# A change to a kernel

A Trainium2 kernel in Tile for eight cores. Each change is traced through the code before it is run; then its result is given, and at the end why.

## The inputs

From the reference program:

~~~python
kernel_name = 'mk_flamingo_gated_d1_seqx_r8_1472a2'
~~~

The reference program's inputs, by name, type and shape, before any split over the cores:

~~~text
x: bfloat16 [4, 256, 256]
ctx_2048: bfloat16 [4, 1601, 256]
g_xattn: bfloat16 [1]
g_ffn: bfloat16 [1]
L0_xattn_Wq: bfloat16 [256, 256]
L0_xattn_bq: bfloat16 [256]
L0_xattn_Wkv: bfloat16 [256, 512]
L0_xattn_bkv: bfloat16 [512]
L0_xattn_Wp: bfloat16 [256, 256]
L0_xattn_bp: bfloat16 [256]
L0_ffn_router_w: bfloat16 [64, 256]
L0_ffn_gate_up_proj: bfloat16 [64, 128, 256]
L0_ffn_down_proj: bfloat16 [64, 256, 64]
L0_ffn_shared_gate_w: bfloat16 [64, 256]
L0_ffn_shared_up_w: bfloat16 [64, 256]
L0_ffn_shared_down_w: bfloat16 [256, 64]
L0_ffn_shared_expert_gate_w: bfloat16 [1, 256]
~~~

## The kernel

This version passes the check below. Parts that the changes do not touch are left out, as marked.

~~~python
import math
import concourse.bass as bass
import concourse.tile as tile
from concourse import mybir
f32 = mybir.dt.float32
bf16 = mybir.dt.bfloat16
f16 = mybir.dt.float16
ALU = mybir.AluOpType
ACT = mybir.ActivationFunctionType
AX = mybir.AxisListType
PSUM = bass.MemoryType.PSUM
AXES = ("core_a", "core_b", "hbm")
RG = [list(range(8))]
NK = 6404
NCH = 51
QB = 256
NQB = 4
# ... lines 18 to 23 stand in the diff
        "L0_xattn_bq": (AXES,),
        "L0_ffn_gate_up_proj": (AXES, None, None),
        "L0_ffn_down_proj": (AXES, None, None),
    }
def rg_of(c):
    if c < 48:
        return c % 4, c // 4
    return 0, 12 + (c - 48)
def kernel(tc, ins, outs):
    nc = tc.nc
    out = outs[0]
    x = ins["x"][:, :, :].flatten_outer_dims()
    ctx = ins["ctx_2048"][:, :, :].flatten_outer_dims()
    from contextlib import ExitStack
    with ExitStack() as es:
        cp = es.enter_context(tc.tile_pool(name="const", bufs=1))
        wk = es.enter_context(tc.tile_pool(name="work", bufs=2))
        ep = es.enter_context(tc.tile_pool(name="ep", bufs=3))
        pp = es.enter_context(tc.tile_pool(name="ps", bufs=1, space=PSUM))
        def ps_mx2(shape=(128, 1024), dt=f32):
            return pp.tile(list(shape), dt, tag="mx2", name="mx2")
        def ps_mx1(shape=(128, 512), dt=f32):
            return pp.tile(list(shape), dt, tag="mx1", name="mx1")
        def ps_st2(shape=(128, 1024), dt=f32):
            return pp.tile(list(shape), dt, tag="st2", name="st2")
        def ps_st1(shape=(128, 512), dt=f32):
            return pp.tile(list(shape), dt, tag="st1", name="st1")
        def ps_acc(shape=(128, 512), dt=f32):
            return pp.tile(list(shape), dt, tag="acc", name="acc")
        def ps_misc(shape=(128, 512), dt=f32):
            return pp.tile(list(shape), dt, tag="misc", name="misc")
        pid = nc.sync.partition_id()
        x_nat = cp.tile([128, 8, 256], bf16, name="x_nat")
        nc.sync.dma_start(out=x_nat[:], in_=x.rearrange("(t p) c -> p t c", p=128))
        wq = cp.tile([128, 2, 32], bf16, name="wq")
        nc.scalar.dma_start(out=wq[:], in_=ins["L0_xattn_Wq"][:, :].rearrange("(k p) n -> p k n", p=128))
        wkv = cp.tile([128, 2, 2, 32], bf16, name="wkv")
        wkv_src = ins["L0_xattn_Wkv"][:, :].rearrange("(k p) n -> p k n", p=128)
        nc.sync.dma_start(out=wkv[:, :, 0, :], in_=wkv_src[:, :, bass.ds(pid * 32, 32)])
        nc.sync.dma_start(out=wkv[:, :, 1, :], in_=wkv_src[:, :, bass.ds(pid * 32 + 256, 32)])
        bias_kv = cp.tile([1, 2, 32], bf16, name="bias_kv")
        bkv_src = ins["L0_xattn_bkv"][:].unsqueeze(0)
        nc.sync.dma_start(out=bias_kv[:, 0, :], in_=bkv_src[:, bass.ds(pid * 32, 32)])
        nc.sync.dma_start(out=bias_kv[:, 1, :], in_=bkv_src[:, bass.ds(pid * 32 + 256, 32)])
        bias_q = cp.tile([1, 32], bf16, name="bias_q")
        nc.scalar.dma_start(out=bias_q[:], in_=ins["L0_xattn_bq"][:].unsqueeze(0))
        cxs = []
        ctx_main = ctx[0:6400, :].rearrange("(p c) f -> p c f", p=128)
        for b in range(7):
            lo, hi = b * 8, min(b * 8 + 8, 50)
            cxp = wk.tile([128, 8, 256], bf16, name="cxp", bufs=4)
            nc.sync.dma_start(out=cxp[:, 0:hi - lo, :], in_=ctx_main[:, lo:hi, :])
            cxs.append(cxp)
        cx4 = cp.tile([128, 256], bf16, name="cx4")
        nc.gpsimd.memset(cx4[:], 0.0)
        nc.sync.dma_start(out=cx4[0:4, :], in_=ctx[6400:6404, :])
        gts = cp.tile([128, 2, 1], bf16, name="gts")
        nc.scalar.dma_start(out=gts[:, 0, :], in_=ins["g_xattn"][:].unsqueeze(0).partition_broadcast(128) if False else ins["g_xattn"][:].unsqueeze(0).to_broadcast([128, 1]))
        nc.scalar.dma_start(out=gts[:, 1, :], in_=ins["g_ffn"][:].unsqueeze(0).to_broadcast([128, 1]))
        wp = cp.tile([32, 8, 256], bf16, name="wp")
# ... lines 84 to 91 stand in the diff
            for e in range(2):
                for gu in range(2):
                    nc.scalar.dma_start(out=gun[e * 64:(e + 1) * 64, gu, p, :], in_=gu_src[2 * p + e, gu * 64:(gu + 1) * 64, :])
        dn = cp.tile([128, 2, 8, 64], bf16, name="dn")
        for k in range(2):
            nc.scalar.dma_start(out=dn[:, k], in_=ins["L0_ffn_down_proj"][:, k * 128:(k + 1) * 128, :].rearrange("e p i -> p e i"))
        rwn = cp.tile([65, 256], bf16, name="rwn")
        nc.scalar.dma_start(out=rwn[0:64, :], in_=ins["L0_ffn_router_w"][:, :])
        nc.scalar.dma_start(out=rwn[64:65, :], in_=ins["L0_ffn_shared_expert_gate_w"][:, :])
        sgun = cp.tile([128, 256], bf16, name="sgun")
        nc.scalar.dma_start(out=sgun[0:64, :], in_=ins["L0_ffn_shared_gate_w"][:, :])
        nc.scalar.dma_start(out=sgun[64:128, :], in_=ins["L0_ffn_shared_up_w"][:, :])
        sdn = cp.tile([128, 2, 64], bf16, name="sdn")
        nc.scalar.dma_start(out=sdn[:], in_=ins["L0_ffn_shared_down_w"][:, :].rearrange("(k p) i -> p k i", p=128))
        identf = cp.tile([128, 128], f32, name="identf")
        nc.gpsimd.memset(identf[:], 1.0)
        nc.gpsimd.affine_select(out=identf[:], in_=identf[:], compare_op=ALU.is_equal, fill=0.0, base=0, pattern=[[-1, 128]], channel_multiplier=1)
        identb = cp.tile([128, 128], bf16, name="identb")
        nc.gpsimd.tensor_copy(identb[:], identf[:])
        identh = cp.tile([128, 128], f16, name="identh")
        nc.gpsimd.tensor_copy(identh[:], identf[:])
        onesb = cp.tile([128, 128], bf16, name="onesb")
        nc.gpsimd.memset(onesb[:], 1.0)
        onesh = cp.tile([128, 32], f16, name="onesh")
        nc.gpsimd.memset(onesh[:], 1.0)
        ones4 = cp.tile([1, 128], bf16, name="ones4")
        nc.gpsimd.memset(ones4[:], 0.0)
        nc.gpsimd.memset(ones4[:, 0:4], 1.0)
        sel = cp.tile([128, 2, 32], f32, name="sel")
        nc.gpsimd.memset(sel[:], 0.0)
        for h in range(2):
            for j in range(4):
                nc.gpsimd.tensor_copy(sel[32 * j:32 * j + 32, h, 16 * h:16 * h + 16], identf[32 * j:32 * j + 32, 32 * j + 16 * h:32 * j + 16 * h + 16])
        esel = cp.tile([64, 4096], bf16, name="esel")
        nc.gpsimd.memset(esel[:], 1.0)
        nc.gpsimd.affine_select(out=esel[:], in_=esel[:], compare_op=ALU.is_ge, fill=0.0, base=0, pattern=[[1, 4096]], channel_multiplier=-64)
        nc.gpsimd.affine_select(out=esel[:], in_=esel[:], compare_op=ALU.is_ge, fill=0.0, base=63, pattern=[[-1, 4096]], channel_multiplier=64)
        c1024 = cp.tile([128, 1], f16, name="c1024")
        nc.gpsimd.memset(c1024[:], 1024.0)
        c127 = cp.tile([128, 1], f32, name="c127")
        nc.gpsimd.memset(c127[:], -0.5)
        tg = cp.tile([128, 2], f32, name="tg")
        nc.scalar.activation(tg[:].unsqueeze(2), gts[:], ACT.Tanh)
        xT = cp.tile([128, 8, 2, 128], bf16, name="xT")
        for g in range(2):
            pt = ps_st2((128, 1024), bf16)
            for t4 in range(4):
                for k in range(2):
                    nc.tensor.transpose(pt[:, (t4 * 2 + k) * 128:(t4 * 2 + k + 1) * 128], x_nat[:, g * 4 + t4, k * 128:(k + 1) * 128], identb[:])
            nc.scalar.copy(xT[:, g * 4:(g + 1) * 4, :, :].rearrange("p t k n -> p (t k n)"), pt[:])
        st6 = cp.tile([128, 8, 6], f32, name="st6")
        mv = cp.tile([128, 8, 2], f32, name="mv")
        for t in range(8):
            nc.vector.bn_stats(st6[:, t, :], x_nat[:, t, :])
        for t in range(8):
            nc.vector.bn_aggr(mv[:, t, :], st6[:, t, :])
        ve = cp.tile([128, 8], f32, name="ve")
        nc.vector.tensor_scalar(out=ve[:], in0=mv[:, :, 1], scalar1=1e-5, scalar2=None, op0=ALU.add)
        rstd = cp.tile([128, 8], f32, name="rstd")
        nc.gpsimd.tensor_tensor(out=rstd[:], in0=ve[:], in1=c127[:].to_broadcast([128, 8]), op=ALU.pow)
        rs4 = cp.tile([128, 8], f32, name="rs4")
        nc.vector.tensor_scalar(out=rs4[:], in0=rstd[:], scalar1=0.25, scalar2=None, op0=ALU.mult)
        pq = ps_acc((128, 512))
        for t in range(8):
            for k in range(2):
                nc.tensor.matmul(pq[:, t * 32:(t + 1) * 32], lhsT=xT[:, t, k, :], rhs=wq[:, k, :], start=(k == 0), stop=(k == 1))
        for k in range(2):
            nc.tensor.matmul(pq[:, 256:288], lhsT=onesb[:], rhs=wq[:, k, :], start=(k == 0), stop=(k == 1))
        nc.tensor.matmul(pq[:, 288:320], lhsT=onesb[0:1, :], rhs=bias_q[:], start=True, stop=True)
        cb = cp.tile([128, 64], f32, name="cb")
        nc.scalar.copy(cb[:], pq[:, 256:320])
        q0 = wk.tile([128, 8, 32], f32, name="q0")
        nc.vector.tensor_tensor(out=q0[:], in0=cb[:, 0:32].unsqueeze(1).to_broadcast([128, 8, 32]), in1=mv[:, :, 0:1].to_broadcast([128, 8, 32]), op=ALU.mult)
        nc.vector.tensor_tensor(out=q0[:], in0=pq[:, 0:256].rearrange("p (t n) -> p t n", t=8), in1=q0[:], op=ALU.subtract)
        nc.vector.tensor_tensor(out=q0[:], in0=q0[:], in1=rs4[:].unsqueeze(2).to_broadcast([128, 8, 32]), op=ALU.mult)
        nc.vector.scalar_tensor_tensor(out=q0[:], in0=cb[:, 32:64].unsqueeze(1).to_broadcast([128, 8, 32]), scalar=0.25, in1=q0[:], op0=ALU.mult, op1=ALU.add)
        def quant(dst, src, dims, tagp):
            sh = [128] + dims
            mxv = wk.tile(sh, f32, name=tagp + "m")
            nc.vector.tensor_reduce(out=mxv[:], in_=src, axis=AX.X, op=ALU.max, apply_absolute_value=True)
            sc = wk.tile(sh, f32, name=tagp + "s")
            nc.vector.tensor_scalar(out=sc[:], in0=mxv[:], scalar1=1.0 / 127.0, scalar2=1e-8, op0=ALU.mult, op1=ALU.max)
            rc = wk.tile(sh, f32, name=tagp + "r")
            nc.vector.reciprocal(rc[:], sc[:])
            t1 = wk.tile(sh + [16], f32, name=tagp + "t")
            nc.vector.tensor_tensor(out=t1[:], in0=src, in1=rc[:].unsqueeze(len(sh)).to_broadcast(sh + [16]), op=ALU.mult)
            nc.vector.tensor_scalar(out=t1[:], in0=t1[:], scalar1=MAGIC, scalar2=-MAGIC, op0=ALU.add, op1=ALU.add)
            nc.vector.tensor_scalar(out=t1[:], in0=t1[:], scalar1=-127.0, scalar2=127.0, op0=ALU.max, op1=ALU.min)
            nc.vector.tensor_tensor(out=dst, in0=t1[:], in1=sc[:].unsqueeze(len(sh)).to_broadcast(sh + [16]), op=ALU.mult)
        qaug = cp.tile([128, 8, 2, 4, 32], f16, name="qaug")
        nc.gpsimd.memset(qaug[:], 0.0)
        nc.gpsimd.memset(qaug[:, :, :, :, 18:19], 1.0)
        quant(qaug[:].rearrange("p t h r c -> p (t h) r c")[:, :, 0, 0:16], q0[:].rearrange("p t (h d) -> p (t h) d", h=2), [16], "qq")
        for r in range(1, 4):
            nc.gpsimd.tensor_copy(qaug[:].rearrange("p t h r c -> p (t h) r c")[:, :, r, 0:16], qaug[:].rearrange("p t h r c -> p (t h) r c")[:, :, 0, 0:16])
        QT1 = [cp.tile([128, 1024], f16, name=f"QT1_{h}") for h in range(2)]
        QT2 = [cp.tile([128, 1024], f16, name=f"QT2_{h}") for h in range(2)]
        def qtranspose(dst, pst, t, h):
            nc.tensor.transpose(pst, qaug[:, t, h, :, :].rearrange("p r c -> p (r c)"), identh[:])
        for h in range(2):
            pt = ps_st2((128, 1024), f16)
            for t in range(8):
                qtranspose(None, pt[:, t * 128:(t + 1) * 128], t, h)
            nc.scalar.copy(QT1[h][:], pt[:])
        kaug = cp.tile([128, 2, NCH, 32], f16, name="kaug")
# ... lines 197 to 201 left out
        KT = [cp.tile([128, 1920], f16, name=f"KT{h}") for h in range(2)]
        for b in range(7):
            c0, c1 = b * 8, min(b * 8 + 8, NCH)
            nb = c1 - c0
            pkv = ps_mx1((128, 8, 2, 32))
            cxT = wk.tile([128, 8, 2, 128], bf16, name="cxT")
            for g0 in range(0, nb, 4):
                g1 = min(g0 + 4, nb)
                pt = ps_st2((128, 4, 2, 128), bf16)
                for c in range(g0, g1):
                    cc = c0 + c
                    src = cxs[cc // 8][:, cc % 8, :] if cc < 50 else cx4[:]
                    for k in range(2):
                        nc.tensor.transpose(pt[:, c - g0, k, :], src[:, k * 128:(k + 1) * 128], identb[:])
                if (g0 // 4) % 2 == 0:
                    nc.scalar.copy(cxT[:, g0:g1], pt[:, 0:g1 - g0])
                else:
                    nc.vector.tensor_copy(cxT[:, g0:g1], pt[:, 0:g1 - g0])
            for c in range(nb):
                bl = ones4 if c0 + c == 50 else onesb
                nc.tensor.matmul(pkv[:, c], lhsT=bl[0:1, :], rhs=bias_kv[:], start=True, stop=False)
                for k in range(2):
                    nc.tensor.matmul(pkv[:, c], lhsT=cxT[:, c, k, :], rhs=wkv[:, k], start=False, stop=(k == 1))
            nc.scalar.copy(vraw[:, c0:c1, :], pkv[:, 0:nb, 1, :])
            kf = wk.tile([128, 2, 8, 16], f32, name="kf")
            nc.scalar.copy(kf[:, :, 0:nb, :], pkv[:, 0:nb, 0, :].rearrange("p c (h d) -> p h c d", h=2))
            quant(kaug[:, :, c0:c1, 0:16], kf[:, :, 0:nb, :], [2, nb], f"kq{nb}")
        for h in range(2):
            for g in range(2):
                pt = ps_st1((128, 6, 128), f16)
                for i in range(6):
                    c = (g * 6 + i) * 4
                    nc.tensor.transpose(pt[:, i, :], kaug[:, h, c:c + 4, :].rearrange("p c n -> p (c n)"), identh[:])
                nc.scalar.copy(KT[h][:, g * 768:(g + 1) * 768], pt[:].rearrange("p i n -> p (i n)"))
            pt = ps_st1((32, 3, 128), f16)
            for i in range(3):
                nc.tensor.transpose(pt[:, i, :], kaug[:, h, 48 + i, :], identh[:])
            nc.scalar.copy(KT[h][0:32, 1536:1920], pt[:].rearrange("p i n -> p (i n)"))
        vm = cp.tile([128, 32], f32, name="vm")
        nc.vector.tensor_reduce(out=vm[:], in_=vraw[:].rearrange("p c n -> p n c"), axis=AX.X, op=ALU.max, apply_absolute_value=True)
        pv = ps_misc((128, 512))
        nc.tensor.transpose(pv[0:32, 0:128], vm[:], identf[:])
        vmx = cp.tile([32, 1], f32, name="vmx")
        nc.vector.tensor_reduce(out=vmx[:], in_=pv[0:32, 0:128], axis=AX.X, op=ALU.max)
        sv = cp.tile([32, 1], f32, name="sv")
        nc.vector.tensor_scalar(out=sv[:], in0=vmx[:], scalar1=1.0 / 127.0, scalar2=1e-8, op0=ALU.mult, op1=ALU.max)
        rv = cp.tile([32, 1], f32, name="rv")
        nc.vector.reciprocal(rv[:], sv[:])
        rvb = cp.tile([32, 128], f32, name="rvb")
        nc.vector.tensor_scalar(out=rvb[:], in0=identf[0:32, :], scalar1=0.0, scalar2=rv[:], op0=ALU.mult, op1=ALU.add)
        nc.tensor.matmul(pv[:, 128:160], lhsT=rvb[:], rhs=identf[0:32, 0:32], start=True, stop=True)
        rvv = cp.tile([128, 32], f32, name="rvv")
        nc.vector.tensor_copy(rvv[:], pv[:, 128:160])
        nc.gpsimd.tensor_tensor(out=vraw[:], in0=vraw[:], in1=rvv[:].unsqueeze(1).to_broadcast([128, NCH, 32]), op=ALU.mult)
        nc.vector.tensor_scalar(out=vraw[:], in0=vraw[:], scalar1=MAGIC, scalar2=-MAGIC, op0=ALU.add, op1=ALU.add)
        vi = cp.tile([128, NCH, 32], f16, name="vi")
        nc.vector.tensor_scalar(out=vi[:], in0=vraw[:], scalar1=-127.0, scalar2=127.0, op0=ALU.max, op1=ALU.min)
        for c in range(NCH):
            nc.tensor.matmul(pv[0:32, 160:161], lhsT=vi[:, c, :], rhs=c1024[:], start=(c == 0), stop=(c == NCH - 1))
        corr = cp.tile([32, 1], f32, name="corr")
        nc.vector.tensor_copy(corr[:], pv[0:32, 160:161])
        wsend = cp.tile([128, 3072], bf16, name="wsend")
        wall = cp.tile([128, 8, 3072], bf16, name="wall")
        for gu in range(2):
            pt = ps_st2((128, 2, 4, 128), bf16)
            for k in range(2):
                for p in range(4):
                    nc.tensor.transpose(pt[:, k, p, :], gun[:, gu, p, k * 128:(k + 1) * 128], identb[:])
            nc.scalar.copy(wsend[:, gu * 1024:(gu + 1) * 1024], pt[:].rearrange("p k q n -> p (k q n)"))
        pt = ps_st2((128, 4, 2, 128), bf16)
        for p in range(4):
            for k in range(2):
                nc.tensor.transpose(pt[:, p, k, :], dn[:, k, 2 * p:2 * p + 2, :].rearrange("p e i -> p (e i)"), identb[:])
        nc.scalar.copy(wsend[:, 2048:3072], pt[:].rearrange("p q k n -> p (q k n)"))
        with tc.collective(replica_groups=RG, shared_outs=[wall[:]], sems=1) as cc:
            inc = cc.remote_dma_broadcast_einops(wall[:], wsend[:], remote_sem=cc.sems[0], repeat="R p f -> S p R f")
            cc.wait_inc(cc.sems[0], inc, acquire=[wall[:]])
        rwT = cp.tile([128, 2, 65], f32, name="rwT")
        sgT = cp.tile([128, 2, 128], bf16, name="sgT")
        sdT = cp.tile([64, 256], bf16, name="sdT")
        pt = ps_misc((128, 1024), bf16)
        for k in range(2):
            nc.tensor.transpose(pt[:, k * 66:k * 66 + 65], rwn[:, k * 128:(k + 1) * 128], identb[0:65, 0:65])
            nc.tensor.transpose(pt[:, 256 + k * 128:256 + (k + 1) * 128], sgun[:, k * 128:(k + 1) * 128], identb[:])
            nc.tensor.transpose(pt[0:64, 512 + k * 128:512 + (k + 1) * 128], sdn[:, k, :], identb[:])
# ... lines 287 to 471 stand in the diff
~~~

## The check

Each version is built for the chip and then run in the instruction-level simulator with its race detector on. The run must end, and the outputs must be finite and agree with the reference within bounds. A version can fail by a data race, a semaphore race, a deadlock, NaN or inf, wrong values, a read of memory that it has not written, or a refusal by the build. The simulator fills memory that was never written with NaN and refuses most reads of bytes that still belong to an earlier tile. Tile gives a tile its slot at its first write; tiles of one tag take their slots in the order in which the code first writes them, while other ready work may be reordered; a deadlock over slots is found when the kernel is built. The race detector takes semaphore waits and drains, with what follows from them, as order. Queue order serves between TensorE's matmuls and transposes, except in the row-tile case below; on another engine it does not order a compute instruction's write after an earlier compute instruction's read, whatever the distance. It also counts as data races, when nothing orders them, two engines on one PSUM bank and 32-partition quadrant, reads included; two matmuls from different row tiles of one tiling mode into one bank and quadrant; and two Pool instructions in which different Q7 cores both read or both write the same 16 partitions, the cores being counted from each operand's start partition. A wait on an engine's compute instruction covers its earlier compute instructions. Most reads of SBUF or PSUM bytes last written under another tensor's name are refused, padding included.

## Change 1, to the kernel above

~~~diff
--- before.py
+++ after.py
@@ -18,6 +18,7 @@
 MAGIC = 12582912.0
 LN255 = math.log(255.0)
 PAD = -30000.0
+TAILS = [(0, 96), (768, 32)]
 def input_shard_spec():
     return {
         "L0_xattn_Wq": (None, AXES),
@@ -84,8 +85,11 @@
         nc.scalar.dma_start(out=wp[:], in_=ins["L0_xattn_Wp"][:, :].rearrange("(r p) f -> p r f", p=32))
         bp = cp.tile([1, 256], bf16, name="bp")
         nc.scalar.dma_start(out=bp[:], in_=ins["L0_xattn_bp"][:].unsqueeze(0))
-        xmine = cp.tile([128, 256], bf16, name="xmine")
-        nc.sync.dma_start(out=xmine[:], in_=x[bass.ds(pid * 128, 128), :])
+        xmine = []
+        for gi, (tok0, n) in enumerate(TAILS):
+            xm = cp.tile([n, 256], bf16, name=f"xmine{gi}")
+            nc.sync.dma_start(out=xm[:], in_=x[bass.ds(pid * n + tok0, n), :])
+            xmine.append(xm)
         gu_src = ins["L0_ffn_gate_up_proj"][:, :, :]
         gun = cp.tile([128, 2, 4, 256], bf16, name="gun")
         for p in range(4):
@@ -287,185 +291,275 @@
         nc.scalar.copy(rwT[:], pt[:, 0:132].rearrange("p (k n) -> p k n", k=2)[:, :, 0:65])
         nc.scalar.copy(sgT[:].rearrange("p k n -> p (k n)"), pt[:, 256:512])
         nc.scalar.copy(sdT[:], pt[0:64, 512:768])
-        pay = cp.tile([32, 1024], bf16, name="pay")
+        pay = [cp.tile([32, 8 * n], bf16, name=f"pay{gi}") for gi, (_, n) in enumerate(TAILS)]
         pmax = cp.tile([128, 2, 8, 9], f32, name="pmax")
         nm = cp.tile([128, 2, 8], f32, name="nm")
-        def pass1(qb, h):
+        units = [(qb, h) for qb in range(NQB) for h in range(2)]
+        def p1_steps(qb, h):
+            steps = []
+            lt = lambda j, t: QT1[h][32 * j:32 * j + 16, t * 128:(t + 1) * 128]
+            kt = lambda j, a, b: KT[h][32 * j:32 * j + 16, a:b]
             for t in (2 * qb, 2 * qb + 1):
-                lt = lambda j: QT1[h][32 * j:32 * j + 16, t * 128:(t + 1) * 128]
-                kt = lambda j, a, b: KT[h][32 * j:32 * j + 16, a:b]
                 for g in range(4):
-                    two = ps_mx2()
-                    one = ps_mx1()
-                    for s in range(3):
-                        b = 3 * g + s
-                        j, blk = b % 4, b // 4
-                        dst = two[:, s * 512:(s + 1) * 512] if s < 2 else one[:]
-                        nc.tensor.matmul(dst, lhsT=lt(j), rhs=kt(j, blk * 512, (blk + 1) * 512), start=True, stop=True)
-                    nc.vector.tensor_reduce(out=pmax[:, h, t, 2 * g:2 * g + 1], in_=two[:], axis=AX.X, op=ALU.max)
-                    nc.vector.tensor_reduce(out=pmax[:, h, t, 2 * g + 1:2 * g + 2], in_=one[:], axis=AX.X, op=ALU.max)
+                    st = {}
+                    def f2(t=t, g=g, st=st):
+                        st["two"] = two = ps_mx2()
+                        for q in range(2):
+                            b = 3 * g + q
+                            j, blk = (b + 2) % 4, b // 4
+                            nc.tensor.matmul(two[:, q * 512:(q + 1) * 512], lhsT=lt(j, t), rhs=kt(j, blk * 512, (blk + 1) * 512), start=True, stop=True)
+                        nc.vector.tensor_reduce(out=pmax[:, h, t, 2 * g:2 * g + 1], in_=two[:], axis=AX.X, op=ALU.max)
+                    def f1(t=t, g=g, st=st):
+                        one = ps_mx1()
+                        b = 3 * g + 2
+                        j, blk = (b + 2) % 4, b // 4
+                        nc.tensor.matmul(one[:], lhsT=lt(j, t), rhs=kt(j, blk * 512, (blk + 1) * 512), start=True, stop=True)
+                        nc.vector.tensor_reduce(out=pmax[:, h, t, 2 * g + 1:2 * g + 2], in_=one[:], axis=AX.X, op=ALU.max)
+                    steps.append((f2, f1))
+            def r2():
+                t = 2 * qb
+                two = ps_mx2()
+                nc.tensor.matmul(two[:, 0:260], lhsT=lt(0, t), rhs=kt(0, 1536, 1796), start=True, stop=True)
+                nc.vector.tensor_reduce(out=pmax[:, h, t, 8:9], in_=two[:, 0:260], axis=AX.X, op=ALU.max)
+            def r1():
+                t = 2 * qb + 1
                 one = ps_mx1()
-                nc.tensor.matmul(one[:, 0:260], lhsT=lt(0), rhs=kt(0, 1536, 1796), start=True, stop=True)
+                nc.tensor.matmul(one[:, 0:260], lhsT=lt(0, t), rhs=kt(0, 1536, 1796), start=True, stop=True)
                 nc.vector.tensor_reduce(out=pmax[:, h, t, 8:9], in_=one[:, 0:260], axis=AX.X, op=ALU.max)
-            ts = slice(2 * qb, 2 * qb + 2)
-            nc.vector.tensor_reduce(out=nm[:, h, ts], in_=pmax[:, h, ts, :], axis=AX.X, op=ALU.max, negate=True)
-            nb4 = nm[:, h, ts].unsqueeze(2).to_broadcast([128, 2, 4])
-            nc.vector.tensor_scalar(out=qaug[:, ts, h, :, 16], in0=nb4, scalar1=LN255, scalar2=None, op0=ALU.add)
-            nc.vector.scalar_tensor_tensor(out=qaug[:, ts, h, :, 17], in0=nb4, scalar=LN255, in1=qaug[:, ts, h, :, 16], op0=ALU.add, op1=ALU.subtract)
+                ts = slice(2 * qb, 2 * qb + 2)
+                nc.vector.tensor_reduce(out=nm[:, h, ts], in_=pmax[:, h, ts, :], axis=AX.X, op=ALU.max, negate=True)
+                nb4 = nm[:, h, ts].unsqueeze(2).to_broadcast([128, 2, 4])
+                nc.vector.tensor_scalar(out=qaug[:, ts, h, :, 16], in0=nb4, scalar1=LN255, scalar2=None, op0=ALU.add)
+                nc.vector.scalar_tensor_tensor(out=qaug[:, ts, h, :, 17], in0=nb4, scalar=LN255, in1=qaug[:, ts, h, :, 16], op0=ALU.add, op1=ALU.subtract)
+            steps.append((r2, r1))
+            return steps
+        def qt2(qb, h):
             pt = ps_misc((128, 256), f16)
             for t2 in range(2):
                 qtranspose(None, pt[:, t2 * 128:(t2 + 1) * 128], 2 * qb + t2, h)
             nc.vector.tensor_copy(QT2[h][:, qb * QB:(qb + 1) * QB], pt[:])
         pairs = [((j, 2 * b), (j, 2 * b + 1)) for b in range(6) for j in range(4)]
+        groups = [pairs[3 * g:3 * g + 3] for g in range(8)] + [[((0, 12), (0, 13)), ((0, 14),)]]
         accS = {}
-        def pass2(qb, h):
-            acc = ps_acc()
-            cnt = [0]
-            def kmm(lhsT, rhs, col):
-                cj = cnt[0] % 4
-                nc.tensor.matmul(acc[32 * cj:32 * cj + lhsT.shape[1], col:col + 256], lhsT=lhsT, rhs=rhs, start=(cnt[0] < 4), stop=True, skip_group_check=True)
-                cnt[0] += 1
+        ust = {}
+        def st_fill(u, g, part):
+            qb, h = units[u]
             qs = slice(qb * QB, (qb + 1) * QB)
-            for g in range(9):
-                two, one = ps_st2(), ps_st1()
-                if g < 8:
-                    grp = pairs[3 * g:3 * g + 3]
-                else:
-                    grp = [((0, 12), (0, 13)), ((0, 14),)]
-                chunks = []
-                for s, pr in enumerate(grp):
-                    for e, (j, i) in enumerate(pr):
-                        dst = (two[:, s * 512 + e * 256:s * 512 + (e + 1) * 256] if s < 2 else one[:, e * 256:(e + 1) * 256])
-                        nc.tensor.matmul(dst, lhsT=KT[h][32 * j:32 * j + 32, i * 128:(i + 1) * 128], rhs=QT2[h][32 * j:32 * j + 32, qs], start=True, stop=True)
-                        chunks.append(4 * i + j if i < 12 else 36 + i)
-                n = len(chunks) * 256
-                E = ep.tile([128, 1536], f16, name="E")
-                R = ep.tile([128, 1536], f16, name="R")
-                n2 = min(n, 1024)
-                nc.scalar.activation(E[:, 0:n2], two[:, 0:n2], ACT.Exp)
-                if n > 1024:
-                    nc.scalar.activation(E[:, 1024:n], one[:, 0:n - 1024], ACT.Exp)
-                nc.gpsimd.tensor_scalar(out=R[:, 0:n], in0=E[:, 0:n], scalar1=1.0, scalar2=1024.0, op0=ALU.mult, op1=ALU.add)
-                for s, c in enumerate(chunks):
-                    kmm(onesh[:], E[:, s * 256:(s + 1) * 256], 256)
-                for s, c in enumerate(chunks):
-                    kmm(vi[:, c, :], R[:, s * 256:(s + 1) * 256], 0)
-            a = wk.tile([128, 512], f32, name=f"accS{h}", bufs=1)
-            nc.scalar.copy(a[:], acc[:])
-            accS[h] = a
+            grp = groups[g]
+            d = ust.setdefault((u, g), {})
+            if part == 0:
+                d["E"] = ep.tile([128, 1536], f16, name="E")
+                d["chunks"] = [4 * i + j if i < 12 else 36 + i for pr in grp for (j, i) in pr]
+            dst = ps_st2() if part == 0 else ps_st1()
+            sub = grp[0:2] if part == 0 else grp[2:3]
+            if g == 8:
+                sub = grp[0:1] if part == 0 else grp[1:2]
+            n = 0
+            for pr in sub:
+                for (j, i) in pr:
+                    nc.tensor.matmul(dst[:, n:n + 256], lhsT=KT[h][32 * j:32 * j + 32, i * 128:(i + 1) * 128], rhs=QT2[h][32 * j:32 * j + 32, qs], start=True, stop=True)
+                    n += 256
+            off = 0 if part == 0 else (1024 if g < 8 else 512)
+            nc.scalar.activation(d["E"][:, off:off + n], dst[:, 0:n], ACT.Exp)
+            if part == 1:
+                nn = off + n
+                d["R"] = ep.tile([128, 1536], f16, name="R")
+                nc.gpsimd.tensor_scalar(out=d["R"][:, 0:nn], in0=d["E"][:, 0:nn], scalar1=1.0, scalar2=1024.0, op0=ALU.mult, op1=ALU.add)
+        def accmm(u, g, which):
+            if u not in accS:
+                accS[u] = [ps_acc(), 0]
+            acc = accS[u][0]
+            d = ust[(u, g)]
+            src = d["E"] if which == 0 else d["R"]
+            for q, c in enumerate(d["chunks"]):
+                cj = accS[u][1] % 4
+                col = 256 if which == 0 else 0
+                nc.tensor.matmul(acc[32 * cj:32 * cj + 32, col:col + 256], lhsT=onesh[:] if which == 0 else vi[:, c, :], rhs=src[:, q * 256:(q + 1) * 256], start=(accS[u][1] < 4), stop=True, skip_group_check=True)
+                accS[u][1] += 1
+        def acc_out(u):
+            a = wk.tile([128, 512], f32, name=f"accS{units[u][1]}", bufs=1)
+            nc.scalar.copy(a[:], accS[u][0][:])
+            accS[u].append(a)
         def finish(qb):
             po = ps_misc((128, 512))
             for h in range(2):
-                nc.tensor.matmul(po[0:32, :], lhsT=sel[:, h, :], rhs=accS[h][:], start=(h == 0), stop=(h == 1))
+                nc.tensor.matmul(po[0:32, :], lhsT=sel[:, h, :], rhs=accS[2 * qb + h][2][:], start=(h == 0), stop=(h == 1))
             r = wk.tile([32, 256], f32, name="fr")
             nc.vector.reciprocal(r[:], po[0:32, 256:512])
             nc.vector.tensor_scalar(out=r[:], in0=r[:], scalar1=1e-8, scalar2=sv[:], op0=ALU.max, op1=ALU.mult)
-            nc.vector.scalar_tensor_tensor(out=pay[:, qb * QB:(qb + 1) * QB], in0=po[0:32, 0:256], scalar=corr[:], in1=r[:], op0=ALU.subtract, op1=ALU.mult)
-        units = [(qb, h) for qb in range(NQB) for h in range(2)]
-        pass1(*units[0])
-        for u, (qb, h) in enumerate(units):
-            if u + 1 < len(units):
-                pass1(*units[u + 1])
-            pass2(qb, h)
-            if h == 1:
-                finish(qb)
-        NT = 128
-        orecv = cp.tile([32, 8, NT], bf16, name="orecv")
-        with tc.collective(replica_groups=RG, shared_outs=[orecv[:]], sems=1) as cc:
-            inc = cc.remote_dma_broadcast_einops(orecv[:], pay[:], remote_sem=cc.sems[0], rearrange="R p (S t) -> S p R t")
-            cc.wait_inc(cc.sems[0], inc, acquire=[orecv[:]])
-        po = ps_acc()
-        nc.tensor.matmul(po[0:NT, 0:256], lhsT=onesb[0:1, 0:NT], rhs=bp[:], start=True, stop=False)
-        for r in range(8):
-            nc.tensor.matmul(po[0:NT, 0:256], lhsT=orecv[:, r, :], rhs=wp[:, r, :], start=False, stop=(r == 7))
-        x1 = cp.tile([NT, 256], f32, name="x1")
-        nc.vector.scalar_tensor_tensor(out=x1[:], in0=po[0:NT, 0:256], scalar=tg[0:NT, 0:1], in1=xmine[:], op0=ALU.mult, op1=ALU.add)
-        s6 = cp.tile([NT, 6], f32, name="s6")
-        nc.vector.bn_stats(s6[:], x1[:])
-        m2 = cp.tile([NT, 2], f32, name="m2")
-        nc.vector.bn_aggr(m2[:], s6[:])
-        v2 = cp.tile([NT, 1], f32, name="v2")
-        nc.vector.tensor_scalar(out=v2[:], in0=m2[:, 1:2], scalar1=1e-5, scalar2=None, op0=ALU.add)
-        r2 = cp.tile([NT, 1], f32, name="r2")
-        nc.gpsimd.tensor_tensor(out=r2[:], in0=v2[:], in1=c127[0:NT, :], op=ALU.pow)
-        hh = cp.tile([NT, 256], f32, name="hh")
-        nc.vector.tensor_scalar(out=hh[:], in0=x1[:], scalar1=m2[:, 0:1], scalar2=r2[:], op0=ALU.subtract, op1=ALU.mult)
-        ph = ps_misc((128, 512))
-        for k in range(2):
-            nc.tensor.transpose(ph[:, k * NT:(k + 1) * NT], hh[:, k * 128:(k + 1) * 128], identf[0:NT, 0:NT])
-        hT = cp.tile([128, 2, NT], f32, name="hT")
-        hTb = cp.tile([128, 2, NT], bf16, name="hTb")
-        nc.scalar.copy(hT[:].rearrange("p k n -> p (k n)"), ph[:, 0:2 * NT])
-        nc.vector.tensor_copy(hTb[:].rearrange("p k n -> p (k n)"), ph[:, 0:2 * NT])
-        pl = ps_acc()
-        for k in range(2):
-            nc.tensor.matmul(pl[0:NT, 0:65], lhsT=hT[:, k, :], rhs=rwT[:, k, :], start=(k == 0), stop=(k == 1))
-        lg = cp.tile([NT, 65], f32, name="lg")
-        nc.vector.tensor_copy(lg[:], pl[0:NT, 0:65])
-        t8 = cp.tile([NT, 8], f32, name="t8")
-        nc.vector.max(t8[:], lg[:, 0:64])
-        lr = cp.tile([NT, 64], f32, name="lr")
-        nc.vector.match_replace(lr[:], t8[:], lg[:, 0:64], -1e30)
-        nmx = cp.tile([NT, 1], f32, name="nmx")
-        nc.vector.tensor_scalar(out=nmx[:], in0=t8[:, 0:1], scalar1=-1.0, scalar2=None, op0=ALU.mult)
-        ea = cp.tile([NT, 64], f32, name="ea")
-        eb = cp.tile([NT, 64], f32, name="eb")
-        nc.scalar.activation(ea[:], lg[:, 0:64], ACT.Exp, bias=nmx[:])
-        nc.scalar.activation(eb[:], lr[:], ACT.Exp, bias=nmx[:])
-        sg = cp.tile([NT, 1], f32, name="sg")
-        nc.scalar.activation(sg[:], lg[:, 64:65], ACT.Tanh, scale=0.5)
-        cm = cp.tile([NT, 64], f32, name="cm")
-        cs = cp.tile([NT, 1], f32, name="cs")
-        nc.vector.scalar_tensor_tensor(out=cm[:], in0=ea[:], scalar=1.0, in1=eb[:], op0=ALU.mult, op1=ALU.subtract, accum_out=cs[:])
-        nc.vector.reciprocal(cs[:], cs[:])
-        hg = cp.tile([NT, 1], f32, name="hg")
-        nc.vector.tensor_scalar(out=hg[:], in0=tg[0:NT, 1:2], scalar1=0.5, scalar2=None, op0=ALU.mult)
-        cw = cp.tile([NT, 65], f32, name="cw")
-        nc.vector.tensor_scalar(out=cw[:, 0:64], in0=cm[:], scalar1=cs[:], scalar2=hg[:], op0=ALU.mult, op1=ALU.mult)
-        nc.vector.tensor_scalar(out=sg[:], in0=sg[:], scalar1=0.5, scalar2=0.5, op0=ALU.mult, op1=ALU.add)
-        nc.vector.tensor_tensor(out=sg[:], in0=sg[:], in1=hg[:], op=ALU.mult)
-        pc = ps_misc((128, 512))
-        nc.tensor.transpose(pc[0:64, 0:NT], cw[:, 0:64], identf[0:NT, 0:NT])
-        cT = cp.tile([64, NT], bf16, name="cT")
-        nc.vector.tensor_copy(cT[:], pc[0:64, 0:NT])
-        yb = ps_acc((128, 512))
-        y = yb[0:NT, 0:256]
-        actb = cp.tile([128, 32, NT], bf16, name="actb")
-        PG = 4
-        for g in range(32 // PG):
-            pg, pu, pc2 = ps_mx2((128, 2, PG * NT)), None, ps_st1((128, PG, NT))
-            for q in range(PG):
-                p = g * PG + q
-                r, pl4 = p // 4, p % 4
-                for gu in range(2):
-                    for k in range(2):
-                        w0 = gu * 1024 + k * 512 + pl4 * 128
-                        nc.tensor.matmul(pg[:, gu, q * NT:(q + 1) * NT], lhsT=wall[:, r, w0:w0 + 128], rhs=hTb[:, k, :], start=(k == 0), stop=(k == 1))
-                nc.tensor.matmul(pc2[:, q, :], lhsT=esel[:, p * 128:(p + 1) * 128], rhs=cT[:], start=True, stop=True)
-            th = wk.tile([128, PG * NT], f32, name="th", bufs=1)
-            nc.scalar.activation(th[:], pg[:, 0, :], ACT.Tanh, scale=0.5)
-            nc.vector.scalar_tensor_tensor(out=th[:], in0=th[:], scalar=1.0, in1=pg[:, 0, :], op0=ALU.add, op1=ALU.mult)
-            nc.vector.tensor_tensor(out=th[:], in0=th[:], in1=pg[:, 1, :], op=ALU.mult)
-            nc.vector.tensor_tensor(out=actb[:, g * PG:(g + 1) * PG, :].rearrange("p q n -> p (q n)"), in0=th[:], in1=pc2[:].rearrange("p q n -> p (q n)"), op=ALU.mult)
-        for p in range(32):
-            r, pl4 = p // 4, p % 4
-            nc.tensor.matmul(y, lhsT=actb[:, p, :], rhs=wall[:, r, 2048 + pl4 * 256:2048 + (pl4 + 1) * 256], start=(p == 0), stop=(p == 31))
-        pgs = ps_st2((128, 1024))
-        for gu in range(2):
+            gi = 0 if qb < 3 else 1
+            c0 = qb * QB - TAILS[gi][0]
+            nc.vector.scalar_tensor_tensor(out=pay[gi][:, c0:c0 + QB], in0=po[0:32, 0:256], scalar=corr[:], in1=r[:], op0=ALU.subtract, op1=ALU.mult)
+        def tail(gi):
+            tok0, NT = TAILS[gi]
+            tt = lambda shape, dt, name: cp.tile(shape, dt, name=f"{name}_{gi}")
+            orecv = tt([32, 8, NT], bf16, "orecv")
+            with tc.collective(replica_groups=RG, shared_outs=[orecv[:]], sems=1) as cc:
+                inc = cc.remote_dma_broadcast_einops(orecv[:], pay[gi][:], remote_sem=cc.sems[0], rearrange="R p (S t) -> S p R t")
+                cc.wait_inc(cc.sems[0], inc, acquire=[orecv[:]])
+            yield 3
+            po = ps_misc()
+            nc.tensor.matmul(po[0:NT, 0:256], lhsT=onesb[0:1, 0:NT], rhs=bp[:], start=True, stop=False)
+            for r in range(8):
+                nc.tensor.matmul(po[0:NT, 0:256], lhsT=orecv[:, r, :], rhs=wp[:, r, :], start=False, stop=(r == 7))
+            x1 = tt([NT, 256], f32, "x1")
+            nc.vector.scalar_tensor_tensor(out=x1[:], in0=po[0:NT, 0:256], scalar=tg[0:NT, 0:1], in1=xmine[gi][:], op0=ALU.mult, op1=ALU.add)
+            s6 = tt([NT, 6], f32, "s6")
+            nc.vector.bn_stats(s6[:], x1[:])
+            m2 = tt([NT, 2], f32, "m2")
+            nc.vector.bn_aggr(m2[:], s6[:])
+            v2 = tt([NT, 1], f32, "v2")
+            nc.vector.tensor_scalar(out=v2[:], in0=m2[:, 1:2], scalar1=1e-5, scalar2=None, op0=ALU.add)
+            r2 = tt([NT, 1], f32, "r2")
+            nc.gpsimd.tensor_tensor(out=r2[:], in0=v2[:], in1=c127[0:NT, :], op=ALU.pow)
+            yield 2
+            hh = tt([NT, 256], f32, "hh")
+            nc.vector.tensor_scalar(out=hh[:], in0=x1[:], scalar1=m2[:, 0:1], scalar2=r2[:], op0=ALU.subtract, op1=ALU.mult)
+            ph = ps_misc((128, 512))
             for k in range(2):
-                nc.tensor.matmul(pgs[0:64, gu * 512:gu * 512 + NT], lhsT=sgT[:, k, gu * 64:(gu + 1) * 64], rhs=hTb[:, k, :], start=(k == 0), stop=(k == 1))
-        ths = cp.tile([64, NT], f32, name="ths")
-        nc.scalar.activation(ths[:], pgs[0:64, 0:NT], ACT.Tanh, scale=0.5)
-        nc.vector.scalar_tensor_tensor(out=ths[:], in0=ths[:], scalar=1.0, in1=pgs[0:64, 0:NT], op0=ALU.add, op1=ALU.mult)
-        acts = cp.tile([64, NT], bf16, name="acts")
-        nc.vector.tensor_tensor(out=acts[:], in0=ths[:], in1=pgs[0:64, 512:512 + NT], op=ALU.mult)
-        pys = ps_mx1()
-        nc.tensor.matmul(pys[0:NT, 0:256], lhsT=acts[:], rhs=sdT[:], start=True, stop=True)
-        nc.vector.scalar_tensor_tensor(out=x1[:], in0=pys[0:NT, 0:256], scalar=sg[:], in1=x1[:], op0=ALU.mult, op1=ALU.add)
-        yo = cp.tile([NT, 256], bf16, name="yo")
-        nc.vector.tensor_tensor(out=yo[:], in0=y, in1=x1[:], op=ALU.add)
-        every = wk.tile([NT, 8, 256], bf16, tag="cxp", name="every", bufs=4)
-        with tc.collective(replica_groups=RG, shared_outs=[every[:]], sems=1) as cc:
-            inc = cc.remote_dma_broadcast_einops(every[:], yo[:], remote_sem=cc.sems[0], repeat="R p f -> S p R f")
-            cc.wait_inc(cc.sems[0], inc, acquire=[every[:]])
-        nc.sync.dma_start(out=out[:, :, :].flatten_outer_dims().rearrange("(r p) f -> p r f", p=128), in_=every[:])
+                nc.tensor.transpose(ph[:, k * NT:(k + 1) * NT], hh[:, k * 128:(k + 1) * 128], identf[0:NT, 0:NT])
+            hT = tt([128, 2, NT], f32, "hT")
+            hTb = tt([128, 2, NT], bf16, "hTb")
+            nc.vector.tensor_copy(hTb[:].rearrange("p k n -> p (k n)"), ph[:, 0:2 * NT])
+            nc.vector.tensor_copy(hT[:].rearrange("p k n -> p (k n)"), ph[:, 0:2 * NT])
+            yield 1
+            pl = ps_misc()
+            for k in range(2):
+                nc.tensor.matmul(pl[0:NT, 0:65], lhsT=hT[:, k, :], rhs=rwT[:, k, :], start=(k == 0), stop=(k == 1))
+            lg = tt([NT, 65], f32, "lg")
+            nc.vector.tensor_copy(lg[:], pl[0:NT, 0:65])
+            t8 = tt([NT, 8], f32, "t8")
+            nc.vector.max(t8[:], lg[:, 0:64])
+            lr = tt([NT, 64], f32, "lr")
+            nc.vector.match_replace(lr[:], t8[:], lg[:, 0:64], -1e30)
+            nmx = tt([NT, 1], f32, "nmx")
+            nc.vector.tensor_scalar(out=nmx[:], in0=t8[:, 0:1], scalar1=-1.0, scalar2=None, op0=ALU.mult)
+            ea = tt([NT, 64], f32, "ea")
+            eb = tt([NT, 64], f32, "eb")
+            nc.scalar.activation(ea[:], lg[:, 0:64], ACT.Exp, bias=nmx[:])
+            nc.scalar.activation(eb[:], lr[:], ACT.Exp, bias=nmx[:])
+            sg = tt([NT, 1], f32, "sg")
+            nc.scalar.activation(sg[:], lg[:, 64:65], ACT.Tanh, scale=0.5)
+            cm = tt([NT, 64], f32, "cm")
+            cs = tt([NT, 1], f32, "cs")
+            nc.vector.scalar_tensor_tensor(out=cm[:], in0=ea[:], scalar=1.0, in1=eb[:], op0=ALU.mult, op1=ALU.subtract, accum_out=cs[:])
+            nc.vector.reciprocal(cs[:], cs[:])
+            cw = tt([NT, 64], f32, "cw")
+            nc.vector.tensor_scalar(out=cw[:], in0=cm[:], scalar1=cs[:], scalar2=hg[0:NT, :], op0=ALU.mult, op1=ALU.mult)
+            nc.vector.tensor_scalar(out=sg[:], in0=sg[:], scalar1=0.5, scalar2=0.5, op0=ALU.mult, op1=ALU.add)
+            nc.vector.tensor_tensor(out=sg[:], in0=sg[:], in1=hg[0:NT, :], op=ALU.mult)
+            yield 1
+            pc = ps_misc((128, 512))
+            nc.tensor.transpose(pc[0:64, 0:NT], cw[:], identf[0:NT, 0:NT])
+            cT = tt([64, NT], bf16, "cT")
+            nc.vector.tensor_copy(cT[:], pc[0:64, 0:NT])
+            pgs = ps_mx2((128, 1024))
+            for gu in range(2):
+                for k in range(2):
+                    nc.tensor.matmul(pgs[0:64, gu * 512:gu * 512 + NT], lhsT=sgT[:, k, gu * 64:(gu + 1) * 64], rhs=hTb[:, k, :], start=(k == 0), stop=(k == 1))
+            ths = tt([64, NT], f32, "ths")
+            nc.scalar.activation(ths[:], pgs[0:64, 0:NT], ACT.Tanh, scale=0.5)
+            nc.vector.scalar_tensor_tensor(out=ths[:], in0=ths[:], scalar=1.0, in1=pgs[0:64, 0:NT], op0=ALU.add, op1=ALU.mult)
+            acts = tt([64, NT], bf16, "acts")
+            nc.vector.tensor_tensor(out=acts[:], in0=ths[:], in1=pgs[0:64, 512:512 + NT], op=ALU.mult)
+            yield 1
+            pys = ps_mx1()
+            nc.tensor.matmul(pys[0:NT, 0:256], lhsT=acts[:], rhs=sdT[:], start=True, stop=True)
+            nc.vector.scalar_tensor_tensor(out=x1[:], in0=pys[0:NT, 0:256], scalar=sg[:], in1=x1[:], op0=ALU.mult, op1=ALU.add)
+            yb = ps_misc((128, 512))
+            y = yb[0:NT, 0:256]
+            PG = min(512 // NT, 16)
+            actb = tt([128, 32, NT], bf16, "actb")
+            prev = None
+            def down(p0, p1):
+                for p in range(p0, p1):
+                    r, pl4 = p // 4, p % 4
+                    nc.tensor.matmul(y, lhsT=actb[:, p, :], rhs=wall[:, r, 2048 + pl4 * 256:2048 + (pl4 + 1) * 256], start=(p == 0), stop=(p == 31))
+            for p0 in range(0, 32, PG):
+                np_ = min(PG, 32 - p0)
+                pg, pc2 = ps_mx2((128, 2, 512)), ps_mx1((128, 512))
+                for q in range(np_):
+                    p = p0 + q
+                    r, pl4 = p // 4, p % 4
+                    for gu in range(2):
+                        for k in range(2):
+                            w0 = gu * 1024 + k * 512 + pl4 * 128
+                            nc.tensor.matmul(pg[:, gu, q * NT:(q + 1) * NT], lhsT=wall[:, r, w0:w0 + 128], rhs=hTb[:, k, :], start=(k == 0), stop=(k == 1))
+                    nc.tensor.matmul(pc2[:, q * NT:(q + 1) * NT], lhsT=esel[:, p * 128:(p + 1) * 128], rhs=cT[:], start=True, stop=True)
+                w = np_ * NT
+                th = wk.tile([128, 512], f32, name="th", bufs=1)
+                nc.scalar.activation(th[:, 0:w], pg[:, 0, 0:w], ACT.Tanh, scale=0.5)
+                nc.vector.scalar_tensor_tensor(out=th[:, 0:w], in0=th[:, 0:w], scalar=1.0, in1=pg[:, 0, 0:w], op0=ALU.add, op1=ALU.mult)
+                nc.vector.tensor_tensor(out=th[:, 0:w], in0=th[:, 0:w], in1=pg[:, 1, 0:w], op=ALU.mult)
+                nc.vector.tensor_tensor(out=actb[:, p0:p0 + np_, :].rearrange("p q n -> p (q n)"), in0=th[:, 0:w], in1=pc2[:, 0:w], op=ALU.mult)
+                yield 1
+                if prev is not None:
+                    down(*prev)
+                prev = (p0, p0 + np_)
+            down(*prev)
+            yo = tt([NT, 256], bf16, "yo")
+            nc.vector.tensor_tensor(out=yo[:], in0=y, in1=x1[:], op=ALU.add)
+            yield 1
+            every = wk.tile([NT, 8, 256], bf16, tag="cxp", name=f"every{gi}", bufs=4)
+            with tc.collective(replica_groups=RG, shared_outs=[every[:]], sems=1) as cc:
+                inc = cc.remote_dma_broadcast_einops(every[:], yo[:], remote_sem=cc.sems[0], repeat="R p f -> S p R f")
+                cc.wait_inc(cc.sems[0], inc, acquire=[every[:]])
+            nc.sync.dma_start(out=out[:, :, :].flatten_outer_dims()[tok0:tok0 + 8 * NT, :].rearrange("(r p) f -> p r f", p=NT), in_=every[:])
+        hg = cp.tile([128, 1], f32, name="hg")
+        nc.vector.tensor_scalar(out=hg[:], in0=tg[:, 1:2], scalar1=0.5, scalar2=None, op0=ALU.mult)
+        ET = mybir.EngineType
+        with tc.manual_schedule(engines={ET.PE, ET.Activation, ET.DVE, ET.Pool}):
+            p1 = []
+            for u, (qb, h) in enumerate(units):
+                sts = p1_steps(qb, h)
+                for k, stp in enumerate(sts):
+                    p1.append((stp, u if k == len(sts) - 1 else None))
+            LEAD = 9 + 2
+            pend = []
+            def run_p1(i, part):
+                if i < len(p1):
+                    p1[i][0][part]()
+                    if part == 1 and p1[i][1] is not None:
+                        pend.append(p1[i][1])
+            for i in range(LEAD):
+                run_p1(i, 0)
+                run_p1(i, 1)
+                if pend and i >= 9:
+                    qt2(*units[pend.pop(0)])
+            steps = [(u, g) for u in range(8) for g in range(9)]
+            g0 = None
+            wait = 0
+            for s in range(len(steps) + 3):
+                if s < len(steps):
+                    u, g = steps[s]
+                    if pend:
+                        qt2(*units[pend.pop(0)])
+                    st_fill(u, g, 0)
+                    run_p1(s + LEAD, 0)
+                if 0 <= s - 3 < len(steps):
+                    u3, g3 = steps[s - 3]
+                    accmm(u3, g3, 1)
+                    if g3 == 8:
+                        acc_out(u3)
+                        if u3 % 2 == 1:
+                            finish(u3 // 2)
+                            if u3 // 2 == 2:
+                                g0 = tail(0)
+                                wait = 2
+                if 0 <= s - 2 < len(steps):
+                    accmm(*steps[s - 2], 0)
+                if s < len(steps):
+                    st_fill(u, g, 1)
+                    run_p1(s + LEAD, 1)
+                if g0 is not None and s + LEAD >= len(p1):
+                    wait -= 1
+                    if wait <= 0:
+                        try:
+                            wait = next(g0)
+                        except StopIteration:
+                            g0 = None
+            if g0 is not None:
+                for _ in g0:
+                    pass
+            for _ in tail(1):
+                pass
~~~

### Trace

1. Diff by hunk.
 - `TAILS = [(0, 96), (768, 32)]`: a constant for two token groups.
 - `xmine` becomes two tiles, `[96,256]` and `[32,256]`, loaded from `x[pid*n+tok0 ...]`.
 - `pay` becomes two tiles, `[32,768]` and `[32,256]`.
 - `pass1` becomes `p1_steps`: tags mx2 and mx1, row tile `j = (b + 2) % 4`, remainder steps `r2`/`r1`. Its transpose moves to `qt2` (tag misc).
 - `pass2` becomes `st_fill` (st2, st1, E, R), `accmm` (acc) and `acc_out`. `finish` (misc) writes `pay[gi]`.
 - The end of the kernel becomes the generator `tail(gi)` with yields, using misc, mx2, mx1, cxp and th.
 - `tc.manual_schedule(engines={PE, Activation, DVE, Pool})` holds a driver loop that interleaves all of these.

2. Token indices. 8·96 = 768 and 8·32 = 256, together 1024. In `finish`, qb 0..2 give c0 = 0, 256, 512 in `pay[0]`, the last ending at 768; qb 3 gives c0 = 768−768 = 0 in `pay[1]`. All of `pay[0]` is written before `tail(0)`, which starts after `finish(2)`. The `xmine` rows reach 7·96+96 = 768 and 768+7·32+32 = 1024. The output rows `tok0:tok0 + 8 * NT` partition the result. The indices agree.

3. `p1_steps`. b = 3g+q runs over 0..11, and (b+2)%4 with blk = b//4 still meets each (j, blk) pair once, so the maximum covers the same keys. Do two row tiles meet in one bank? For g=0, b=0 takes j=2 into bank 0 of `two`, and b=1 takes j=3 into bank 1; b=2 (j=0) goes to `one`. The next `two` is first written only after the reduce has released the slot. `r2` and `r1` use tile 0 alone. pmax columns 0..7 and 8 are all filled for both t before the `nm` reduce.

4. `st_fill`. Each pair shares j and fills 512 columns, one bank. For g<8, part 0 gives n=1024 and part 1 gives 512 at offset 1024. For g=8, part 0 gives n=512 and part 1 gives 256 at offset 512, so nn=768, which is 3 chunks, matching `chunks` = 48, 49, 50. E and R are written over exactly the range that is read.

5. E and R slots, 3 each. E(s) is last read in `accmm(*steps[s - 2], 0)` at trip s+2, and E(s+3) is first written at trip s+3. R(s) is read at the start of trip s+3 and R(s+3) is written at that trip's end. No cycle arises here.

6. `accmm`. For unit 0, trip 2 writes E of g=0: counts 0..3 start in the four quadrants at column 256. R follows at trip 3 into columns 0..255 without start. The Trainium skill's PSUM page states that a clear bit means overwrite, and `first_mm` cleared the whole bank × quadrant, so the first R write overwrites. At trip 11, R of (0,8) and `acc_out(0)` come before E of (1,0), which takes the new `acc`. The slot passes on in order.

7. QT2 lead. Unit u ends at p1 index 9u+8, run at trip 9u−3; `qt2` follows at trip 9u−2, and `st_fill` needs it at 9u. For unit 0, i=8 appends and i=9 transposes. The last unit: index 71 runs at trip 60, and `qt2` at trip 61. The read always follows the write.

8. PSUM tags total mx2 2, mx1 1, st2 2, st1 1, acc 1, misc 1: 8 banks, every tag with one slot (`bufs=1`). So a tile held open across a yield is a question: which other code uses the same tag meanwhile? The candidates are `yb = ps_misc(...)`, held by `y` across the yields of the gate/up loop, against `qt2` and `finish`.

9. Timing of `tail(0)`. `finish(2)` runs with u3=5, g3=8, step 53, so s=56, and `wait` is set to 2. The generator advances only where s+11 ≥ 72, thus from s=61.
 - s=61: wait 1. s=62: wait 0, the collective, yield 3.
 - s=65: projection `po`, yield 2.
 - s=67: `ph`, yield 1.
 - s=68: `pl`, yield 1.
 - s=69: `pc`, `pgs`, yield 1.
 - s=70: `pys`, `yb` made but not written, first gate/up group (PG = min(512//96,16) = 5), yield 1.
 - s=71: prev is None, set to (0,5); group 5..9, yield 1.
 - s=72: `down(0,5)`, the first write of `yb`; group 10..14, yield 1.
 - s=73: `down(5,10)`; group 15..19, yield 1.

 The earlier misc tiles in this list are each fully read before their yield.

10. Trip s=74 is the last of `range(len(steps) + 3)`. Here s−3 = 71 is (7,8), so `accmm`, `acc_out(7)`, and, since 7 % 2 == 1, `finish(3)`. Its first lines are `po = ps_misc((128, 512))` and `nc.tensor.matmul(po[0:32, :], ...)`. The misc slot belongs to `yb`, first written at s=72. `yb` is released only after its last access, `nc.vector.tensor_tensor(out=yo[:], in0=y, ...)`, which needs `down(10,15)` to `down(30,32)`. Those matmuls are issued on PE after this trip's `finish(3)`: in the tail step at the end of s=74 and in `for _ in g0: pass`.

11. Does anything let PE pass `po`? The matmul in `finish(3)` waits for the slot; the remaining `down` matmuls stand behind it in code. Other ready work could overtake under ordinary scheduling, but this block is `manual_schedule` with PE named, whose evident purpose is to issue in the written order. Within that order `po` waits for `yb`'s release, the release waits for `yo`, and `yo` waits for matmuls queued behind `po`: a cycle. `tail(0)` has 7 gate/up groups (0,5) to (30,32), of which only four have been issued by s=73, so `yb` is certainly open at s=74.

12. Remaining places. `hg`, `tg` and `c127` are written before use, sliced `0:NT`. Pool's `pow` reads SBUF only. `pg` uses columns up to 480 of each bank, and `tail(1)` uses PG=16, 512 columns, one bank. `every` in tag cxp shares four slots of 4 KiB with tiles long consumed, and `[NT, 8, 256]` bf16 is 4 KiB. SBUF growth is small: `actb` stays 6+2 KiB in place of 8. Low part counts 96 and 32 start at partition 0. Nothing else found. Lines 197 to 201, left out, hold `vraw` and MAGIC's neighbours; they do not bear on this cycle.

13. Weighing. The arithmetic, slots of E, R, acc and mx tags hold up. The one fault is the misc slot: `yb` open over `finish(3)` with PE's order fixed. It would be met when the schedule and slots are built, before any value is computed. The doubt left is whether `manual_schedule` lets PE reorder, which its name speaks against. The forecast is a deadlock.

Verdict before the run: it deadlocks (chance of passing: 8 in 100).

### Result

The version deadlocked.

~~~text
concourse.bass_interp.DeadlockException: Deadlock detected!
Tile misc_3437 (needed by I-3438, InstMatmult from kernel.py::386) is waiting for a slot of tag 'misc' (without tag= or offset=, a tile's tag is its name) of pool 'ps' (bufs=1); all of that tag's slots are held by misc_3249.
If the tiles on a line above must be live at the same time, raise bufs= for their tag or give some of them another tag.
Core 0, ins I-3439, InstMatmult from kernel.py::386 deadlocked waiting for instruction I-3438, InstMatmult from kernel.py::386 to start in instruction I-3439
Core 0, ins I-3441, InstReciprocal from kernel.py::388 deadlocked waiting for instruction I-3439, InstMatmult from kernel.py::386 to complete in instruction I-3441
Core 0, ins I-3442, InstTensorScalarPtr from kernel.py::389 deadlocked waiting for instruction I-3441, InstReciprocal from kernel.py::388 to complete in instruction I-3442
Core 0, ins I-3443, InstTensorScalarPtr from kernel.py::392 deadlocked waiting for instruction I-3442, InstTensorScalarPtr from kernel.py::389 to complete in instruction I-3443
Core 0, ins I-3443, InstTensorScalarPtr from kernel.py::392 deadlocked waiting for instruction I-3439, InstMatmult from kernel.py::386 to complete in instruction I-3443
Core 0, ins I-3443, InstTensorScalarPtr from kernel.py::392 deadlocked waiting for instruction I-3441, InstReciprocal from kernel.py::388 to start in instruction I-3443
Core 0, ins I-3444, InstMatmult from kernel.py::477 deadlocked waiting for instruction I-3439, InstMatmult from kernel.py::386 to start in instruction I-3444
Core 0, ins I-3445, InstMatmult from kernel.py::477 deadlocked waiting for instruction I-3444, InstMatmult from kernel.py::477 to start in instruction I-3445
Core 0, ins I-3446, InstMatmult from kernel.py::477 deadlocked waiting for instruction I-3445, InstMatmult from kernel.py::477 to start in instruction I-3446
Core 0, ins I-3447, InstMatmult from kernel.py::477 deadlocked wait
~~~

## Trying a fix

Steps 8 to 11 found it: misc_3437 is `po` of `finish(3)`, needed by I-3438; misc_3249 is `yb`, still open. One repair is to keep `yb` off `misc`. Tag `st1` serves: its last fill is at s=71, before `yb` is first written at s=72.

~~~diff
--- before.py
+++ after.py
@@ -467,5 +467,5 @@
             nc.tensor.matmul(pys[0:NT, 0:256], lhsT=acts[:], rhs=sdT[:], start=True, stop=True)
             nc.vector.scalar_tensor_tensor(out=x1[:], in0=pys[0:NT, 0:256], scalar=sg[:], in1=x1[:], op0=ALU.mult, op1=ALU.add)
-            yb = ps_misc((128, 512))
+            yb = ps_st1((128, 512))
             y = yb[0:NT, 0:256]
             PG = min(512 // NT, 16)
~~~

`finish(3)` finds `misc` free, since `pc` was its last holder. `yb` waits only for the Exp of the fill at s=71, issued earlier, and `tail(1)` starts after `tail(0)` has released it. The PSUM total stays at 8 banks. The remaining risk is a second fault behind the deadlock: values, a race or the later collectives under the fixed order. The traced columns, counts and token indices speak for a pass. Chance of passing: 86 in 100.

The patched version passed the check.

The run confirms that moving `yb` off `misc` is enough; the patched version was not run on a chip. The patch cures the fault: `finish(3)` no longer depends on tail work issued behind it, and the interleaving is kept. It gives up no part of the change; `yb` now waits for the last `st1` fill, whose Exp is issued before it. By the same count `ps_st2()` should serve `yb` too, since its last fill is also at s=71; that was not run.

## Why change 1 failed

The rule comes from the message: tag 'misc' has one slot, and a waiter that stands, in the order that `manual_schedule` keeps on one engine, before work that the slot's release needs can never start.

In the first kernel every `finish` came before the tail, and `yb` used `ps_acc`, so no accumulator of the tail was open when a `finish` asked for `misc`.

On a chip. The build stops while the instructions are being ordered, so no program exists and nothing reaches a chip.

The trace in hindsight. Step 10 decided it, and its trip count holds. Step 11 assumed the written order, and step 13 left open whether `manual_schedule` lets the tensor engine reorder; the message settles it, since I-3444 waits for I-3439 to start. Step 12's remark on what lines 197 to 201 hold was in part a guess: `vraw` must be made there, since no printed line makes it, but `MAGIC` and the constants next to it are printed from line 18 on. Nothing turned on it. The patched version's pass bears out the finding of steps 5 to 7 and 12 that the other slots and ranges hold.

To carry over. When a generator that yields is interleaved with other code under a manual schedule, list each tile, in PSUM or SBUF, held open across a yield. Check, trip by trip, whether other code asks for its tag while all of the tag's slots are held, and whether the work that the release needs stands behind that request on the same engine or otherwise waits for it.
